# A change to a kernel

A Trainium2 kernel in raw Bass. Each change is traced through the code before it is run; then its result is given, and at the end why.

## The inputs

From the reference program:

~~~python
kernel_name = 'mk_prb_d1_jaxref_r8_3d9be5'
~~~

The reference program's inputs, by name, type and shape:

~~~text
L0_attn_x: float32 [16, 256, 128]
L0_attn_Wq: float32 [8, 8]
L0_attn_Wk: float32 [8, 8]
L0_attn_Wv: float32 [8, 8]
L0_ffn_gate_w: float32 [128, 16]
L0_ffn_gate_b: float32 [16]
L0_ffn_w1: float32 [16, 128, 176]
L0_ffn_b1: float32 [16, 176]
L0_ffn_w3: float32 [16, 128, 176]
L0_ffn_b3: float32 [16, 176]
L0_ffn_w2: float32 [16, 176, 128]
L0_ffn_b2: float32 [16, 128]
L0_ffn_sw1: float32 [128, 352]
L0_ffn_sb1: float32 [352]
L0_ffn_sw3: float32 [128, 352]
L0_ffn_sb3: float32 [352]
L0_ffn_sw2: float32 [352, 128]
L0_ffn_sb2: float32 [128]
~~~

## The kernel

This version passes the check below. Lines that stand in the diff are not repeated here, as marked.

~~~python
import concourse.bass as bass
from concourse import mybir
from contextlib import ExitStack
ALU = mybir.AluOpType
ACT = mybir.ActivationFunctionType
AX = mybir.AxisListType
F32 = mybir.dt.float32
BF16 = mybir.dt.bfloat16
I32 = mybir.dt.int32
U32 = mybir.dt.uint32
P = 128
C, T = 16, 256
N = C * T
NT = N // P
GT = 4
NG = NT // GT
GW = GT * P
H, D = 16, 8
NE, F = 16, 176
FH = F // 2
F2 = 2 * F
# ... lines 22 to 39 stand in the diff
class Chain:
    def __init__(self, eng, sem):
        self.eng, self.sem, self.base, self.n = eng, sem, 0, 0
    def did(self, ins):
        ins.then_inc(self.sem, 1)
        self.n += 1
    def sync(self, ins=None):
        if ins is not None:
            self.did(ins)
        self.eng.wait_ge(self.sem, self.base + self.n)
    def turn(self, start, it, per):
        self.base, self.n = start + it * per, 0
    def after(self, total):
        self.base, self.n = 0, total
def build(nc, d):
    ctx = ExitStack()
    with ctx:
        def sb(name, shape, dt=F32):
            return ctx.enter_context(nc.sbuf_tensor(name, shape, dt))
        def sem(name):
            return ctx.enter_context(nc.semaphore(name))
        xslot = nc.dram_tensor("xslot", (NS * P, ROW), F32).ap()
        ydram = nc.dram_tensor("ydram", (NY, P), F32).ap()
        bdram = nc.dram_tensor("bdram", (3, NBIAS), BF16).ap()
        kc = sb("kc", [P, KW])
        ubf = sb("ubf", [P, P], BF16)
        obf = sb("obf", [P, P], BF16)
# ... lines 67 to 74 stand in the diff
        rstd = sb("rstd", [P, NT])
        xsum = sb("xsum", [P, C])
        wqk = sb("wqk", [P, 3, P])
        wbd = sb("wbd", [P, 3, P])
# ... lines 79 to 85 stand in the diff
        sbc = sb("sbc", [P, NB, 2])
        fw = sb("fw", [P, NS * ROW])
        fill = fw[:, :].rearrange("p (s r) -> p s r", r=ROW)
        w13 = fw[:, 0:NE * F2]
        w2 = fw[0:FH, NE * F2:NE * (F2 + 2 * P)]
        braw = sb("braw", [P, NBIAS // P])
        bres = sb("bres", [P, NBIAS // P])
        bprt = sb("bprt", [P, 3, NBIAS // P], BF16)
        bsp = sb("bsp", [3, NBIAS], BF16)
        Vb = sb("Vb", [P, C, P])
        lg = sb("lg", [P, NT, NE])
# ... lines 97 to 103 stand in the diff
        m2 = sb("m2", [P, NT, NE])
        mbf = sb("mbf", [P, NT, NE], BF16)
        tj = sb("tj", [P, NE, NT])
        gj = sb("gj", [P, NE, NT])
        one = sb("one", [P, NE * NT])
        slot = sb("slot", [P, NT, NE])
        sm = sb("sm", [P, 8, NT])
        se = sb("se", [P, 8, NE])
        ntl = sb("ntl", [P, NE], I32)
        idx = sb("idx", [P, 2, NT], I32)
        ecmp = sb("ecmp", [1, NS, NE])
        emf = sb("emf", [1, NS])
        emi = sb("emi", [1, NS], I32)
# ... lines 117 to 130 stand in the diff
        MX, MX2, R1, R2, SUM, CW1, CW2 = range(7)
        NEX, TLF, PIN, BAS, OFF = range(5)
        ident = kc[:, K_ID:K_ID + P]
        rev_b = kc[:, K_REV:K_REV + NE].rearrange("p (a e) -> p a e", a=1).to_broadcast([P, NT, NE])
        def over_e(col):
            return col.rearrange("p (t a) -> p t a", a=1).to_broadcast([P, NT, NE])
        l_x = [sem(f"l_x{g}") for g in range(NG)]
        x_in = sem("x_in")
        l_kc, l_ws, l_sh, l_w13, l_w2, l_b = (sem(n) for n in ("l_kc", "l_ws", "l_sh", "l_w13", "l_w2", "l_b"))
# ... lines 140 to 180 stand in the diff
            return not fixed or 0 <= j < NS
# ... lines 182 to 187 stand in the diff
                if g == 0:
# ... lines 189 to 196 stand in the diff
            sp.dma_start(sw2[0:96, 2, :], d["sw2"][256:SF, :]).then_inc(l_sh, 16)
            sp.dma_start(sbc[:, 0:2, :], d["sb_a"]).then_inc(l_sh, 16)
            sp.dma_start(sbc[0:96, 2:3, :], d["sb_b"]).then_inc(l_sh, 16)
            for g in range(NG):
                sp.wait_ge(l_x[g], 16)
                sp.sem_inc(x_in, 1)
# ... lines 203 to 215 stand in the diff
                    sp.wait_ge(r_meta, j - UN + 1)
                sp.dma_start(RX[:, u, :], xs_v[j]).then_inc(d_rx[u], 16)
            for u in range(UN):
                load(u, u, None)
            with sp.Fori(0, NS // UN - 1) as it:
                for u in range(UN):
# ... lines 222 to 241 stand in the diff
            def gate():
                pool.sem_inc(p_gate, 1)
            pool.memset(one[:], 1.0)
            ch.did(pool.memset(fw[:, :], 0.0))
            pool.wait_ge(l_kc, 16)
            ch.sync()
            ch.did(pool.tensor_copy(fill[:, :, P:P + 1].bitcast(I32),
                                    kc[:, K_PAD:K_PAD + NS].bitcast(I32).rearrange("p (s a) -> p s a", a=1)))
            ch.did(pool.tensor_copy(XR[:, :, P:P + 1].bitcast(I32),
                                    kc[:, K_TOK:K_TOK + NT].bitcast(I32).rearrange("p (s a) -> p s a", a=1)))
# ... lines 252 to 275 stand in the diff
                    turn = (j + 1) // UN if fixed else None
                    pool.wait_ge(d_rx[v], 16 * (turn + 1) if fixed else j_turn(j, u, 1) * 16 + 16)
                    pool.wait_ge(d_y[v], 16 * turn if fixed else j_turn(j, u, 1) * 16)
                    gate()
                    pool.tensor_copy(meta[:, v, :], RX[:, v, P:ROW]).then_inc(r_meta, 1)
                if has(j - 3, fixed):
                    v = (u - 3) % UN
                    pool.wait_ge(r_y, j - 2)
                    pool.wait_ge(r_meta, j - 2)
                    gate()
# ... lines 286 to 299 stand in the diff
            with dve.Fori(0, NG) as g:
                dve.wait_ge(x_in, g + 1)
# ... lines 302 to 311 stand in the diff
            ch.did(dve.tensor_tensor(mean, me, mo, ALU.add))
            ch.sync(dve.tensor_tensor(var, ve, vo, ALU.add))
            ch.did(dve.tensor_tensor(dm, dm, dm, ALU.mult))
# ... lines 315 to 351 stand in the diff
            dve.tensor_tensor(lg[:], psL, gb[:].rearrange("p (a e) -> p a e", a=1).to_broadcast([P, NT, NE]),
                              ALU.add).then_inc(s_lg, 1)
            mxa = se[:, 6:8, :].rearrange("p a e -> p (a e)")
            ch.did(dve.tensor_reduce(mxa, psS.rearrange("p c r -> p r c"), AX.X, ALU.max))
            dve.wait_ge(s_lg, 1)
            ch.sync(dve.tensor_reduce(sm[:, MX, :], lg[:], AX.X, ALU.max))
            dve.tensor_tensor(ex[:], lg[:], over_e(sm[:, MX, :]), ALU.subtract).then_inc(s_dl, 1)
            dve.tensor_tensor(sd[:], psS, mxa.rearrange("p (a r) -> p a r", a=1).to_broadcast([P, C, 2 * H]),
                              ALU.subtract).then_inc(s_ds, 1)
            def pick(logits, mx, r, m):
                ch.sync(dve.tensor_tensor(eq[:], logits[:], over_e(sm[:, mx, :]), ALU.is_equal))
                ch.sync(dve.tensor_tensor(eq[:], eq[:], rev_b, ALU.mult))
                ch.sync(dve.tensor_reduce(sm[:, r, :], eq[:], AX.X, ALU.max))
                ch.sync(dve.tensor_tensor(m[:], over_e(sm[:, r, :]), rev_b, ALU.is_equal))
            pick(lg, MX, R1, m1)
            ch.sync(dve.scalar_tensor_tensor(out=lg2[:].rearrange("p t e -> p (t e)"), in0=m1[:].rearrange("p t e -> p (t e)"),
                                             scalar=-BIG, in1=lg[:].rearrange("p t e -> p (t e)"), op0=ALU.mult, op1=ALU.add))
            ch.sync(dve.tensor_reduce(sm[:, MX2, :], lg2[:], AX.X, ALU.max))
            pick(lg2, MX2, R2, m2)
            dve.tensor_tensor(mbf[:], m1[:], m2[:], ALU.add).then_inc(s_m, 1)
            dve.wait_ge(s_exg, 1)
            ch.did(dve.tensor_reduce(sm[:, SUM, :], ex[:], AX.X, ALU.add))
            ch.sync(dve.tensor_tensor(eq[:], ex[:], m2[:], ALU.mult))
            ch.did(dve.tensor_reduce(sm[:, CW2, :], eq[:], AX.X, ALU.add))
# ... lines 376 to 381 stand in the diff
            ch.did(dve.tensor_tensor_scan(gjf, one[:], tjf, 0.0, ALU.mult, ALU.add))
            ch.sync(dve.tensor_reduce(se[:, NEX, :], tj[:], AX.X, ALU.add))
            ch.did(dve.tensor_tensor(gj[:], gj[:], tj[:], ALU.subtract))
            ch.sync(dve.tensor_scalar(ntl[:], se[:, NEX, :], 127.0, None, ALU.add))
            ch.sync(dve.tensor_scalar(ntl[:], ntl[:], 7, None, ALU.arith_shift_right))
            ch.sync(dve.tensor_copy(se[:, TLF, :], ntl[:]))
            ch.sync(dve.tensor_tensor_scan(se[:, PIN, :], one[:, 0:NE], se[:, TLF, :], 0.0, ALU.mult, ALU.add))
            ch.sync(dve.tensor_tensor(se[:, BAS, :], se[:, PIN, :], se[:, TLF, :], ALU.subtract))
            ch.sync(dve.scalar_tensor_tensor(out=se[:, OFF, :], in0=se[:, BAS, :], scalar=float(P),
                                             in1=gj[:, :, 0], op0=ALU.mult, op1=ALU.subtract))
            ch.sync(dve.tensor_tensor(slot[:], gj[:].rearrange("p e t -> p t e"),
                                      se[:, OFF:OFF + 1, :].to_broadcast([P, NT, NE]), ALU.add))
            ch.sync(dve.tensor_tensor(slot[:], slot[:], PS[:, 6, :].rearrange("p (t e) -> p t e", e=NE), ALU.add))
            ch.did(dve.tensor_tensor(eq[:], slot[:], m1[:], ALU.mult))
            ch.sync(dve.tensor_tensor(lg2[:], slot[:], m2[:], ALU.mult))
            ch.did(dve.tensor_reduce(sm[:, R1, :], eq[:], AX.X, ALU.add))
            ch.sync(dve.tensor_reduce(sm[:, R2, :], lg2[:], AX.X, ALU.add))
            dve.tensor_copy(idx[:, 0, :], sm[:, R1, :]).then_inc(s_idx, 1)
            dve.tensor_copy(idx[:, 1, :], sm[:, R2, :]).then_inc(s_idx, 1)
            ch.sync(dve.tensor_tensor(
                ecmp[:], kc[0:1, K_TILE:K_TILE + NS].rearrange("p (s a) -> p s a", a=1).to_broadcast([1, NS, NE]),
# ... lines 403 to 414 stand in the diff
                    dve.tensor_tensor(sS[0:m, b, c, :], sS[0:m, b, c, :], sG[0:m, b, c, :], ALU.mult).then_inc(s_sm, 1)
            def add_z(g, b):
# ... lines 417 to 452 stand in the diff
                if has(j - 0, fixed):
                    b = u % 2
                    dve.wait_ge(r_sg, j + 1)
                    dve.wait_ge(r_at, max(j - 1, 0) if fixed else j - 1)
                    dve.tensor_tensor(ra[:, b, :], sg[:, b, :], PS[:, 2 + b, F:F2], ALU.mult).then_inc(r_a, 1)
                if has(j - 2, fixed):
                    b, v = u % 2, (u - 2) % UN
                    dve.wait_ge(r_dn, j - 1)
                    dve.wait_ge(r_meta, j - 1)
                    if not fixed:
                        dve.wait_ge(d_y[v], j_turn(j, u, -2) * 16)
                    elif j - 2 >= UN:
# ... lines 465 to 503 stand in the diff
            act.activation(pr[:].rearrange("p c r -> p (c r)"), sd[:].rearrange("p c r -> p (c r)"), ACT.Exp,
                           scale=float(P) ** -0.5).then_inc(s_exa, 1)
            for q, bank in enumerate((6, 7, 4, 5)):
                act.wait_ge(s_v, q + 1)
                act.activation(Vb[:, GT * q:GT * q + GT, :].rearrange("p c e -> p (c e)"), PS[:, bank, :],
                               ACT.Copy).then_inc(s_vb, 1)
            def gates(g, b, first):
                for c, (_, m) in enumerate(SCH):
                    k = c % 2 if b == 0 else (c + 1) % 2
                    act.wait_ge(s_up, g * NB + c + 1)
                    if not first:
                        act.wait_ge(s_z, g - 1)
                    act.activation(sS[0:m, b, c, :], PS[0:m, k, :], ACT.Silu, bias=sbc[0:m, c, 0:1]).then_inc(s_sg, 1)
                    act.activation(sG[0:m, b, c, :], PS[0:m, 2 + k, :], ACT.Identity, bias=sbc[0:m, c, 1:2]).then_inc(s_sg, 1)
            act.wait_ge(l_sh, 96)
            gates(0, 0, True)
            gates(1, 1, True)
            with act.Fori(1, NG // 2) as it:
                for b in range(2):
                    gates(it * 2 + b, b, False)
            def run(j, u, fixed):
                if has(j + 1, fixed):
                    b = (u + 1) % 2
                    act.wait_ge(r_tp, j + 2)
                    act.wait_ge(r_up, max(j, 0) if fixed else j)
                    act.activation(rxT[:, b, :], PS[:, b, 0:P], ACT.Copy).then_inc(r_xt, 1)
                if has(j, fixed):
                    b = u % 2
                    act.wait_ge(r_up, j + 1)
                    act.wait_ge(r_a, max(j - 1, 0) if fixed else j - 1)
                    act.activation(sg[:, b, :], PS[:, 2 + b, 0:F], ACT.Silu).then_inc(r_sg, 1)
                if has(j - 1, fixed):
                    b = (u - 1) % 2
                    act.wait_ge(r_at, j)
# ... lines 538 to 585 stand in the diff
                    pe.wait_ge(s_lg, 1)
                    pe.wait_ge(s_ds, 1)
                pe.matmul(PS[:, bank, :], kc[:, K_ONE:K_ONE + P], Qv[:, GT * q:GT * q + GT, :].rearrange("p c e -> p (c e)"),
                          start=True, stop=True).then_inc(s_v, 1)
            def up(g, b, first):
                for c, (f, m) in enumerate(SCH):
                    k = c % 2 if b == 0 else (c + 1) % 2
                    n = g * NB + c
                    if not (first and b == 0 and c < 2):
                        pe.wait_ge(s_sg, 2 * n - 2)
                    xv = xnT[:, bass.ds(g * GW, GW)]
                    pe.matmul(PS[0:m, k, :], sw1[:, f:f + m], xv, start=True, stop=True)
                    pe.matmul(PS[0:m, 2 + k, :], sw3[:, f:f + m], xv, start=True, stop=True).then_inc(s_up, 1)
            def down(g, b, first):
                pe.wait_ge(s_sm, g * NB + NB)
# ... lines 601 to 611 stand in the diff
            pe.wait_ge(k_bf, 1)
            pe.wait_ge(s_m, 1)
            pe.wait_ge(s_vb, C // GT)
# ... lines 615 to 620 stand in the diff
                for b in range(2):
                    up(it * 2 + b, b, False)
                for b in range(2):
# ... lines 624 to 637 stand in the diff
                    pe.wait_ge(d_rx[v], 16 * ((j + 1) // UN + 1) if fixed else j_turn(j, u, 1) * 16 + 16)
                    pe.wait_ge(r_xt, max(j, 0) if fixed else j)
# ... lines 640 to 651 stand in the diff
                    pe.wait_ge(r_att, max(j - 2, 0) if fixed else j - 2)
                    pe.transpose(PS[0:FH, 4 + b, 0:P], ra[:, b, 0:FH], ident)
# ... lines 654 to 660 stand in the diff
                    for k in range(2):
# ... lines 662 to 667 stand in the diff
    k = np.zeros((P, KW), np.float32)
    i, j = np.arange(P)[:, None], np.arange(P)[None, :]
    k[:, K_ID:K_ID + P] = i == j
    k[:, K_BLK:K_BLK + P] = i // D == j // D
    k[:, K_U:K_U + P] = i < j
    k[:, K_ONE:K_ONE + P] = 1
    k[:, K_BO:K_BO + H] = i // D == np.arange(H)[None, :]
# ... lines 675 to 681 stand in the diff
def arrays_of(inp):
    import numpy as np
    a = {n: np.asarray(v) for n, v in inp.items()}
    f = "L0_ffn_"
    w13 = np.concatenate([a[f + "w1"], a[f + "w3"]], axis=2)
    b13 = np.concatenate([a[f + "b1"], a[f + "b3"]], axis=1)
    r = {
        "x": a["L0_attn_x"].reshape(N, P),
        "kc": constants(),
# ... lines 691 to 698 stand in the diff
        "w13": w13.transpose(1, 0, 2).reshape(P, NE * F2),
        "w2": a[f + "w2"].reshape(NE, 2, FH, P).transpose(2, 0, 1, 3).reshape(FH, NE * 2 * P),
    }
    return {n: np.ascontiguousarray(v) for n, v in r.items()}
def program(nc, arrays):
    d = {n: nc.dram_tensor(f"in_{n}", v.shape, mybir.dt.from_np(v.dtype), kind="ExternalInput").ap()
         for n, v in arrays.items()}
    d["out"] = nc.dram_tensor("out_0", (N, P), F32, kind="ExternalOutput").ap()
    build(nc, d)
def kernel(**inputs):
    import concourse.bacc as bacc
    from concourse.bass_utils import run_bass_kernel_spmd
    arrays = arrays_of(inputs)
    nc = bacc.Bacc("TRN2", target_bir_lowering=False, num_devices=1)
    program(nc, arrays)
    r = run_bass_kernel_spmd(nc, [{f"in_{n}": v for n, v in arrays.items()}], core_ids=[0])
    return r.results[0]["out_0"].reshape(C, T, P)
~~~

## The check

Each version is built for the chip and then run in the instruction-level simulator with its race detector on. The run must end, and the outputs must be finite and agree with the reference within bounds. A version can fail by a data race, a semaphore race, a deadlock, NaN or inf, wrong values, a read of memory that it has not written, or a refusal by the build. The simulator fills memory that was never written with NaN and refuses most reads of bytes that still belong to an earlier tile.

## Change 1, to the kernel above

~~~diff
--- before.py
+++ after.py
@@ -22,18 +22,21 @@
 SF = 352
 SCH = [(0, 128), (128, 128), (256, 96)]
 NB = len(SCH)
+CT = C // (NG // 2)
 NS = 80
 UN = 8
 ROW = P + 2
+YL = 4
 EPS = 1e-5
 BIG = 3.0e38
-NBIAS = NE * (F2 + P)
+NBIAS = NE * (F2 + P) + P
 K_ID, K_BLK, K_U, K_ONE = 0, 128, 256, 384
 K_BO = 512
 K_REV = K_BO + H
 K_TILE = K_REV + NE
 K_TOK = K_TILE + NS
-K_PAD = K_TOK + NT
+K_TOK2 = K_TOK + NT
+K_PAD = K_TOK2 + NT
 K_EPS = K_PAD + NS
 KW = K_EPS + 2
 NY = 2 * N + NS * P
@@ -67,8 +70,6 @@
         X = sb("X", [P, NT, P])
         XR = sb("XR", [P, NT, ROW])
         xnT = sb("xnT", [P, N])
-        xns = sb("xns", [P, 2, GT, P])
-        xTs = sb("xTs", [P, 2, GW])
         prod = sb("prod", [P, 2, GW])
         st = sb("st", [P, NT, 6])
         mv = sb("mv", [P, 3, NT])
@@ -79,7 +80,6 @@
         mbd = sb("mbd", [P, P])
         gw = sb("gw", [P, NE])
         gb = sb("gb", [P, NE])
-        sb2 = sb("sb2", [P, P])
         sw1 = sb("sw1", [P, SF])
         sw3 = sb("sw3", [P, SF])
         sw2 = sb("sw2", [P, NB, P])
@@ -97,7 +97,8 @@
         ex = sb("ex", [P, NT, NE])
         sd = sb("sd", [P, C, 2 * H])
         pr = sb("pr", [P, C, 2 * H])
-        at = sb("at", [P, 2, 2, P])
+        at = sb("at", [P, CT, 2, P])
+        alt = sb("alt", [P, NT, 2])
         eq = sb("eq", [P, NT, NE])
         lg2 = sb("lg2", [P, NT, NE])
         m1 = sb("m1", [P, NT, NE])
@@ -117,14 +118,14 @@
         sS = sb("sS", [P, 2, NB, GW])
         sG = sb("sG", [P, 2, NB, GW])
         Qv = sG[:].rearrange("p b c w -> p (b c w)")[:, 0:C * P].rearrange("p (c e) -> p c e", c=C)
-        yl = sS[:].rearrange("p b c w -> p (b c w)")[:, 0:4 * GW].rearrange("p (b k w) -> p b k w", b=2, k=2)
-        ob = sS[:].rearrange("p b c w -> p (b c w)")[:, 4 * GW:6 * GW].rearrange("p (b w) -> p b w", b=2)
+        yl = XR[:].rearrange("p t r -> p (t r)")[:, 0:YL * 2 * GW].rearrange("p (b t k e) -> p b t k e", b=YL, k=2, e=P)
+        ob = sS[:].rearrange("p b c w -> p (b c w)")[:, 0:YL * GW].rearrange("p (b w) -> p b w", b=YL)
         RX = sb("RX", [P, UN, ROW])
         meta = sb("meta", [P, UN, 2])
-        xTs_w = xTs[:].rearrange("p b w -> p (b w)")
-        rxT = xTs_w[:, 0:2 * P].rearrange("p (b w) -> p b w", b=2)
-        sg = xTs_w[:, 2 * P:2 * P + 2 * F].rearrange("p (b w) -> p b w", b=2)
-        ra = xTs_w[:, 2 * P + 2 * F:2 * P + 4 * F].rearrange("p (b w) -> p b w", b=2)
+        prod_w = prod[:].rearrange("p b w -> p (b w)")
+        rxT = prod_w[:, 0:2 * P].rearrange("p (b w) -> p b w", b=2)
+        sg = prod_w[:, 2 * P:2 * P + 2 * F].rearrange("p (b w) -> p b w", b=2)
+        ra = prod_w[:, 2 * P + 2 * F:2 * P + 4 * F].rearrange("p (b w) -> p b w", b=2)
         raT = sb("raT", [FH, 2, 2 * P])
         yb = sb("yb", [P, UN, P])
         PS = ctx.enter_context(nc.psum_tensor("PS", [P, 8, 512], F32))
@@ -140,41 +141,38 @@
         cd, ca, cp = sem("cd"), sem("ca"), sem("cp")
         k_bf, k_wbd, k_mbd, k_bprt = sem("k_bf"), sem("k_wbd"), sem("k_mbd"), sem("k_bprt")
         d_bst, d_bld, d_fill = sem("d_bst"), sem("d_bld"), sem("d_fill")
-        s_var, s_std, s_xn, s_xr, s_tp, s_xt, s_xc = (sem(n) for n in ("s_var", "s_std", "s_xn", "s_xr", "s_tp", "s_xt", "s_xc"))
+        s_st, s_var, s_std, s_xn, s_tp, s_xt = (sem(n) for n in ("s_st", "s_var", "s_std", "s_xn", "s_tp", "s_xt"))
         s_y, s_pr, s_sc = sem("s_y"), sem("s_pr"), sem("s_sc")
         s_lg, s_dl, s_ds, s_exg, s_exa, s_q, s_v, s_vb = (sem(n) for n in ("s_lg", "s_dl", "s_ds", "s_exg", "s_exa", "s_q", "s_v", "s_vb"))
         s_m, s_rk, s_em, s_idx, s_cw = (sem(n) for n in ("s_m", "s_rk", "s_em", "s_idx", "s_cw"))
         s_up, s_sg, s_sm, s_z, s_za = (sem(n) for n in ("s_up", "s_sg", "s_sm", "s_z", "s_za"))
-        s_at, s_ax, s_x2 = sem("s_at"), sem("s_ax"), sem("s_x2")
-        d_sc = [sem("d_sc0"), sem("d_sc1")]
+        s_at, s_ax = sem("s_at"), sem("s_ax")
+        d_sc = [[sem(f"d_sc{k}{h}") for h in range(2)] for k in range(2)]
         d_rx = [sem(f"d_rx{u}") for u in range(UN)]
         d_y = [sem(f"d_y{u}") for u in range(UN)]
         r_meta, r_tp, r_xt, r_up, r_sg, r_a, r_at, r_att, r_dn, r_y = (
             sem(n) for n in ("r_meta", "r_tp", "r_xt", "r_up", "r_sg", "r_a", "r_at", "r_att", "r_dn", "r_y"))
-        d_yl = [sem("d_yl0"), sem("d_yl1")]
-        d_o = [sem("d_o0"), sem("d_o1")]
+        d_yl = [sem(f"d_yl{b}") for b in range(YL)]
+        d_o = [sem(f"d_o{b}") for b in range(YL)]
         p_gate = sem("p_gate")
         s_f1, s_f2 = sem("s_f1"), sem("s_f2")
         x_v = d["x"].rearrange("(t p) e -> p t e", p=P)
         out_v = d["out"].rearrange("(t p) e -> p t e", p=P)
-        y_v = ydram[0:2 * N, :].rearrange("(k t p) e -> k p t e", k=2, p=P)
+        y_v = ydram[0:2 * N, :].rearrange("(p t k) e -> p t k e", t=NT, k=2)
         xs_v = xslot.rearrange("(s p) r -> s p r", p=P)
         def j_turn(j, u, ahead):
             return loop_it[0] + (u + ahead) // UN
         loop_it = [None]
-        def steps(eng, run, chain=None, per=0):
+        def steps(eng, run, top=None):
             turns = (NS - 4) // UN
             for j in range(-1, 3 + UN):
                 run(j, j, True)
-            start = chain.n if chain else 0
             with eng.Fori(1, turns) as it:
                 loop_it[0] = it
-                if chain:
-                    chain.turn(start, it, per)
+                if top:
+                    top(it)
                 for u in range(3, 3 + UN):
                     run(it * UN + u, u, False)
-            if chain:
-                chain.after(start + turns * per)
             for j in range(3 + turns * UN, NS + 4):
                 run(j, j, True)
         def has(j, fixed):
@@ -182,6 +180,7 @@
         block = ctx.enter_context(nc.Block())
         @block.sync
         def _(sp):
+            sp.dma_start(braw[:], d["biases"]).then_inc(l_b, 16)
             sp.dma_start(kc[:], d["kc"]).then_inc(l_kc, 16)
             for g in range(NG):
                 sp.dma_start(X[:, g * GT:(g + 1) * GT, :], x_v[:, g * GT:(g + 1) * GT, :]).then_inc(l_x[g], 16)
@@ -189,8 +188,6 @@
                     sp.dma_start(wqk[:].rearrange("p a b -> p (a b)"), d["wqk"]).then_inc(l_ws, 16)
                     sp.dma_start(gw[:], d["gate_w"]).then_inc(l_ws, 16)
                     sp.dma_start(gb[:], d["gate_b"].to_broadcast([P, NE])).then_inc(l_ws, 16)
-                    sp.dma_start(sb2[:], d["sb2"].to_broadcast([P, P])).then_inc(l_ws, 16)
-                    sp.dma_start(braw[:], d["biases"]).then_inc(l_b, 16)
             sp.dma_start(sw1[:], d["sw1"]).then_inc(l_sh, 16)
             sp.dma_start(sw3[:], d["sw3"]).then_inc(l_sh, 16)
             sp.dma_start(sw2[:, 0:2, :], d["sw2"][0:256, :].rearrange("(c p) n -> p c n", p=P)).then_inc(l_sh, 16)
@@ -203,13 +200,9 @@
             sp.wait_ge(d_fill, 16)
             sp.dma_start(w13, d["w13"]).then_inc(l_w13, 16)
             sp.dma_start(w2, d["w2"]).then_inc(l_w2, 16)
-            sp.wait_ge(k_bprt, 1)
-            for k in range(3):
-                sp.dma_start(bdram[k].rearrange("(p w) -> p w", p=P), bprt[:, k, :]).then_inc(d_bst, 16)
-            sp.wait_ge(d_bst, 48)
-            sp.dma_start(bsp[:], bdram).then_inc(d_bld, 16)
-            sp.wait_ge(d_sc[0], 16 * NT)
-            sp.wait_ge(d_sc[1], 16 * NT)
+            for k in range(2):
+                for h in range(2):
+                    sp.wait_ge(d_sc[k][h], 16 * (NT // 2))
             def load(j, u, turn):
                 if turn is not None:
                     sp.wait_ge(r_tp, j - UN + 1)
@@ -222,20 +215,16 @@
                     load((it + 1) * UN + u, u, it)
             for u in range(UN):
                 sp.wait_ge(d_y[u], 16 * (NS // UN))
-            def fetch(g, b, first):
-                if not first:
-                    sp.wait_ge(s_f2, g - 1)
-                sp.dma_start(yl[:, b, 0, :].rearrange("p (t e) -> p t e", t=GT),
-                             y_v[0][:, bass.ds(g * GT, GT), :]).then_inc(d_yl[b], 16)
-                sp.dma_start(yl[:, b, 1, :].rearrange("p (t e) -> p t e", t=GT),
-                             y_v[1][:, bass.ds(g * GT, GT), :]).then_inc(d_yl[b], 16)
-            fetch(0, 0, True)
-            fetch(1, 1, True)
-            with sp.Fori(0, NG // 2 - 1) as it:
-                for b in range(2):
-                    fetch(it * 2 + 2 + b, b, False)
-            for b in range(2):
-                sp.wait_ge(d_o[b], 16 * (NG // 2))
+            def fetch(g, b):
+                sp.dma_start(yl[:, b], y_v[:, bass.ds(g * GT, GT), :, :]).then_inc(d_yl[b], 16)
+            for b in range(YL):
+                fetch(b, b)
+            with sp.Fori(0, NG // YL - 1) as it:
+                for b in range(YL):
+                    sp.wait_ge(s_f2, it * YL + b + 1)
+                    fetch(it * YL + YL + b, b)
+            for b in range(YL):
+                sp.wait_ge(d_o[b], 16 * (NG // YL))
         @block.gpsimd
         def _(pool):
             ch = Chain(pool, cp)
@@ -252,24 +241,24 @@
             ch.sync()
             pool.dma_start(xslot.rearrange("(p s) r -> p (s r)", p=P),
                            fw[:, :]).then_inc(d_fill, 16)
-            with pool.Fori(0, NG // 2) as it:
-                for b in range(2):
-                    g = it * 2 + b
-                    pool.wait_ge(s_xn, g + 1)
-                    pool.tensor_copy(XR[:, bass.ds(g * GT, GT), 0:P], xns[:, b]).then_inc(s_xr, 1)
-                    pool.wait_ge(s_xt, 2 * g + 2)
-                    pool.tensor_copy(xnT[:, bass.ds(g * GW, GW)], xTs[:, b]).then_inc(s_xc, 1)
+            ch.did(pool.tensor_copy(alt[:, :, 0:1].bitcast(I32),
+                                    kc[:, K_TOK2:K_TOK2 + NT].bitcast(I32).rearrange("p (s a) -> p s a", a=1)))
+            pool.wait_ge(s_xt, 2 * NG)
+            pool.wait_ge(k_wbd, 1)
             pool.tensor_tensor(Qv, xsum[:].rearrange("p (c a) -> p c a", a=1).to_broadcast([P, C, P]),
                                wbd[:, 2:3, :].to_broadcast([P, C, P]), ALU.mult).then_inc(s_q, 1)
-            pool.tensor_tensor(X[:], X[:], sb2[:].rearrange("p (a e) -> p a e", a=1).to_broadcast([P, NT, P]),
-                               ALU.add).then_inc(s_x2, 1)
             pool.wait_ge(d_fill, 16)
             pool.wait_ge(s_idx, 2)
+            pool.wait_ge(s_cw, 2)
             for k in range(2):
-                pool.wait_ge(s_cw, k + 1)
-                for t in range(NT):
-                    pool.indirect_dma_start(xslot, bass.IndirectOffsetOnAxis(ap=idx[:, k, t:t + 1], axis=0),
-                                            XR[:, t, :], None).then_inc(d_sc[k], 16)
+                for h in range(2):
+                    half = slice(h * NT // 2, (h + 1) * NT // 2)
+                    if k == 1:
+                        pool.wait_ge(d_sc[0][h], 16 * (NT // 2))
+                        ch.sync(pool.tensor_copy(XR[:, half, P:ROW], alt[:, half, :]))
+                    for t in range(half.start, half.stop):
+                        pool.indirect_dma_start(xslot, bass.IndirectOffsetOnAxis(ap=idx[:, k, t:t + 1], axis=0),
+                                                XR[:, t, :], None).then_inc(d_sc[k][h], 16)
             def run(j, u, fixed):
                 if has(j + 1, fixed):
                     v = (u + 1) % UN
@@ -286,14 +275,15 @@
                     pool.indirect_dma_start(ydram, bass.IndirectOffsetOnAxis(ap=meta[:, v, 0:1].bitcast(I32), axis=0),
                                             yb[:, v, :], None).then_inc(d_y[v], 16)
             steps(pool, run)
-            with pool.Fori(0, NG // 2) as it:
-                for b in range(2):
-                    g = it * 2 + b
-                    pool.wait_ge(d_yl[b], it * 32 + 32)
-                    pool.tensor_tensor(yl[:, b, 0, :], yl[:, b, 0, :], yl[:, b, 1, :], ALU.add).then_inc(s_f1, 1)
         @block.vector
         def _(dve):
             ch = Chain(dve, cd)
+            dve.wait_ge(l_b, 16)
+            ch.sync(dve.tensor_copy(bprt[:, 0, :], braw[:]))
+            ch.sync(dve.tensor_tensor(bres[:], braw[:], bprt[:, 0, :], ALU.subtract))
+            ch.sync(dve.tensor_copy(bprt[:, 1, :], bres[:]))
+            ch.sync(dve.tensor_tensor(bres[:], bres[:], bprt[:, 1, :], ALU.subtract))
+            dve.tensor_copy(bprt[:, 2, :], bres[:]).then_inc(k_bprt, 1)
             dve.wait_ge(l_kc, 16)
             dve.tensor_copy(ubf[:], kc[:, K_U:K_U + P])
             dve.tensor_copy(obf[:], kc[:, K_ONE:K_ONE + P]).then_inc(k_bf, 1)
@@ -302,10 +292,8 @@
                 for t in range(GT):
                     ins = dve.bn_stats(st[:, bass.ds(g * GT + t, 1), :].rearrange("p a s -> p (a s)"),
                                        X[:, bass.ds(g * GT + t, 1), :].rearrange("p a s -> p (a s)"))
-                ch.turn(0, g, 1)
-                ch.did(ins)
-            ch.after(NG)
-            ch.sync()
+                ins.then_inc(s_st, 1)
+            dve.wait_ge(s_st, NG)
             me, mo, ve, vo = (st[:, :, k] for k in (1, 4, 2, 5))
             mean, var, dm = mv[:, 0, :], mv[:, 1, :], mv[:, 2, :]
             ch.did(dve.tensor_tensor(dm, me, mo, ALU.subtract))
@@ -315,37 +303,26 @@
             ch.did(dve.tensor_scalar(mean, mean, 0.5, None, ALU.mult))
             ch.sync(dve.tensor_scalar(var, var, 1.0 / P, None, ALU.mult))
             dve.scalar_tensor_tensor(out=var, in0=dm, scalar=0.25, in1=var, op0=ALU.mult, op1=ALU.add).then_inc(s_var, 1)
-            dve.wait_ge(l_ws, 64)
+            dve.wait_ge(l_ws, 48)
             dve.tensor_tensor(wbd[:], wqk[:], kc[:, K_BLK:K_BLK + P].rearrange("p (a b) -> p a b", a=1)
                               .to_broadcast([P, 3, P]), ALU.mult).then_inc(k_wbd, 1)
             dve.wait_ge(s_std, 1)
             ch.sync(dve.reciprocal(rstd[:], rstd[:]))
-            def norm(g, b, first):
-                if not first:
-                    dve.wait_ge(s_tp, g - 1)
-                    dve.wait_ge(s_xr, g - 1)
-                for t in range(GT):
-                    ins = dve.tensor_scalar(
-                        xns[:, b, t, :], X[:, bass.ds(g * GT + t, 1), :].rearrange("p a s -> p (a s)"),
-                        mv[:, 0, bass.ds(g * GT + t, 1)],
-                        rstd[:, bass.ds(g * GT + t, 1)], ALU.subtract, ALU.mult)
+            def norm(g):
+                for t in range(g * GT, (g + 1) * GT):
+                    ins = dve.tensor_scalar(XR[:, t, 0:P], X[:, t, :], mean[:, t:t + 1], rstd[:, t:t + 1],
+                                            ALU.subtract, ALU.mult)
                 ins.then_inc(s_xn, 1)
-            def products(g, b, first):
+            norm(0)
+            norm(1)
+            for g in range(NG):
+                if g + 2 < NG:
+                    norm(g + 2)
                 dve.wait_ge(s_y, g + 1)
-                if not first:
+                if g >= 2:
                     dve.wait_ge(s_sc, g - 1)
-                dve.tensor_tensor(prod[:, b, :], PS[:, 2 + b, :], xTs[:, b, :], ALU.mult).then_inc(s_pr, 1)
-            norm(0, 0, True)
-            norm(1, 1, True)
-            for b in range(2):
-                norm(2 + b, b, False)
-                products(b, b, True)
-            with dve.Fori(1, NG // 2 - 1) as it:
-                for b in range(2):
-                    norm(it * 2 + 2 + b, b, False)
-                    products(it * 2 + b, b, False)
-            for b in range(2):
-                products(NG - 2 + b, b, False)
+                dve.tensor_tensor(prod[:, g % 2, :], PS[:, 2 + g % 2, :], xnT[:, g * GW:(g + 1) * GW],
+                                  ALU.mult).then_inc(s_pr, 1)
             dve.wait_ge(s_sc, NG)
             psL = PS[:, 4, :].rearrange("p (t e) -> p t e", e=NE)
             psS = PS[:, 5, :].rearrange("p (c r) -> p c r", c=C)
@@ -376,6 +353,8 @@
             ch.sync(dve.reciprocal(sm[:, CW1, :], sm[:, SUM, :]))
             ch.did(dve.tensor_tensor(sm[:, CW2, :], sm[:, CW2, :], sm[:, CW1, :], ALU.mult))
             dve.tensor_copy(XR[:, :, P + 1:P + 2], sm[:, CW1, :].rearrange("p (t a) -> p t a", a=1)).then_inc(s_cw, 1)
+            ch.sync()
+            dve.tensor_copy(alt[:, :, 1:2], sm[:, CW2, :].rearrange("p (t a) -> p t a", a=1)).then_inc(s_cw, 1)
             dve.wait_ge(s_rk, 1)
             ch.sync(dve.tensor_copy(tj[:], PS[:, 7, :].rearrange("p (t e) -> p e t", e=NE)))
             tjf, gjf = tj[:].rearrange("p e t -> p (e t)"), gj[:].rearrange("p e t -> p (e t)")
@@ -403,12 +382,6 @@
                 se[0:1, PIN:PIN + 1, :].to_broadcast([1, NS, NE]), ALU.is_ge))
             ch.sync(dve.tensor_reduce(emf[:], ecmp[:], AX.X, ALU.add))
             dve.tensor_scalar(emi[:], emf[:], float(NE - 1), None, ALU.min).then_inc(s_em, 1)
-            dve.wait_ge(l_b, 16)
-            ch.sync(dve.tensor_copy(bprt[:, 0, :], braw[:]))
-            ch.sync(dve.tensor_tensor(bres[:], braw[:], bprt[:, 0, :], ALU.subtract))
-            ch.sync(dve.tensor_copy(bprt[:, 1, :], bres[:]))
-            ch.sync(dve.tensor_tensor(bres[:], bres[:], bprt[:, 1, :], ALU.subtract))
-            dve.tensor_copy(bprt[:, 2, :], bres[:]).then_inc(k_bprt, 1)
             def gated(g, b):
                 for c, (_, m) in enumerate(SCH):
                     dve.wait_ge(s_sg, 2 * (g * NB + c) + 2)
@@ -417,36 +390,34 @@
                 dve.wait_ge(s_z, g + 1)
                 v = X[:, bass.ds(g * GT, GT), :].rearrange("p t e -> p (t e)")
                 dve.tensor_tensor(v, PS[:, 4 + b, :], v, ALU.add).then_inc(s_za, 1)
+            def attend(part):
+                for k in range(CT):
+                    c = part * CT + k
+                    prv = pr[:, bass.ds(c, 1), :].rearrange("p a (b h) -> p (a b) h", b=2).rearrange(
+                        "p b (h a) -> p b h a", a=1).to_broadcast([P, 2, H, D])
+                    vbv = Vb[:, bass.ds(c, 1), :].rearrange("p a (h e) -> p a h e", h=H).to_broadcast([P, 2, H, D])
+                    ins = dve.tensor_tensor(at[:, k].rearrange("p b (h e) -> p b h e", h=H), prv, vbv, ALU.mult)
+                ins.then_inc(s_at, 1)
+                dve.wait_ge(s_at, part + 1)
+                xv = X[:, bass.ds(part * CT * 2, CT * 2), :].rearrange("p t e -> p (t e)")
+                dve.tensor_tensor(xv, xv, at[:].rearrange("p k b e -> p (k b e)"), ALU.add).then_inc(s_ax, 1)
             gated(0, 0)
             gated(1, 1)
-            dve.wait_ge(s_x2, 1)
-            add_z(0, 0)
-            add_z(1, 1)
-            dve.wait_ge(d_sc[0], 16 * NT)
-            rowno = XR[:, :, P:P + 1].bitcast(I32)
-            ch.did(dve.tensor_scalar(rowno, rowno, N, None, ALU.add))
-            dve.wait_ge(cd, ch.n)
-            dve.tensor_copy(XR[:, :, P + 1:P + 2], sm[:, CW2, :].rearrange("p (t a) -> p t a", a=1)).then_inc(s_cw, 1)
             dve.wait_ge(s_exa, 1)
-            asum = se[:, 4:6, :].rearrange("p a e -> p (a e)")
+            asum = se[:, 6:8, :].rearrange("p a e -> p (a e)")
             ch.sync(dve.tensor_reduce(asum, pr[:].rearrange("p c r -> p r c"), AX.X, ALU.add))
             ch.sync(dve.reciprocal(asum, asum))
             ch.sync(dve.tensor_tensor(pr[:], pr[:], asum.rearrange("p (a r) -> p a r", a=1).to_broadcast([P, C, 2 * H]), ALU.mult))
             dve.wait_ge(s_vb, C // GT)
-            dve.wait_ge(s_za, 2)
-            start = ch.n
-            with dve.Fori(0, C) as c:
-                ch.turn(start, c, 2)
-                prv = pr[:, bass.ds(c, 1), :].rearrange("p a (b h) -> p (a b) h", b=2).rearrange(
-                    "p b (h a) -> p b h a", a=1).to_broadcast([P, 2, H, D])
-                vbv = Vb[:, bass.ds(c, 1), :].rearrange("p a (h e) -> p a h e", h=H).to_broadcast([P, 2, H, D])
-                ch.sync(dve.tensor_tensor(at[:, 0].rearrange("p b (h e) -> p b h e", h=H), prv, vbv, ALU.mult))
-                xv = X[:, bass.ds(c * 2, 2), :]
-                ch.sync(dve.tensor_tensor(xv, xv, at[:, 0], ALU.add))
-            ch.after(start + 2 * C)
+            attend(0)
+            dve.wait_ge(s_ax, 1)
+            add_z(0, 0)
+            add_z(1, 1)
             with dve.Fori(1, NG // 2) as it:
                 for b in range(2):
                     gated(it * 2 + b, b)
+                attend(it)
+                dve.wait_ge(s_ax, it + 1)
                 for b in range(2):
                     add_z(it * 2 + b, b)
             def run(j, u, fixed):
@@ -465,39 +436,37 @@
                         dve.wait_ge(d_y[v], 16 * ((j - 2) // UN))
                     dve.tensor_scalar(yb[:, v, :], PS[:, 6 + b, 0:P], meta[:, v, 1:2], None, ALU.mult).then_inc(r_y, 1)
             steps(dve, run)
-            def close(it, first):
-                for b in range(2):
-                    g = it * 2 + b
-                    dve.wait_ge(s_f1, g + 1)
-                    if not first:
-                        dve.wait_ge(d_o[b], it * 16)
-                    dve.tensor_tensor(ob[:, b, :], yl[:, b, 0, :],
-                                      X[:, bass.ds(g * GT, GT), :].rearrange("p t e -> p (t e)"), ALU.add).then_inc(s_f2, 1)
-            close(0, True)
-            with dve.Fori(1, NG // 2) as it:
-                close(it, False)
+            def close(g, b, it):
+                dve.wait_ge(d_yl[b], it * 16 + 16)
+                if not isinstance(it, int):
+                    dve.wait_ge(d_o[b], it * 16)
+                o = ob[:, b].rearrange("p (t e) -> p t e", t=GT)
+                dve.tensor_tensor(o, yl[:, b, :, 0, :], X[:, bass.ds(g * GT, GT), :], ALU.add).then_inc(s_f1, 1)
+                dve.wait_ge(s_f1, g + 1)
+                dve.tensor_tensor(o, o, yl[:, b, :, 1, :], ALU.add).then_inc(s_f2, 1)
+            for b in range(YL):
+                close(b, b, 0)
+            with dve.Fori(1, NG // YL) as it:
+                for b in range(YL):
+                    close(it * YL + b, b, it)
         @block.scalar
         def _(act):
+            act.wait_ge(k_bprt, 1)
+            for k in range(3):
+                act.dma_start(bdram[k].rearrange("(p w) -> p w", p=P), bprt[:, k, :]).then_inc(d_bst, 16)
+            act.wait_ge(d_bst, 48)
+            act.dma_start(bsp[:], bdram).then_inc(d_bld, 16)
             act.wait_ge(s_var, 1)
             act.wait_ge(l_kc, 16)
             act.activation(rstd[:], mv[:, 1, :], ACT.Sqrt,
                            bias=kc[:, K_EPS:K_EPS + 1]).then_inc(s_std, 1)
             act.wait_ge(k_mbd, 1)
             act.activation(mbd[:], PS[:, 6, 0:P], ACT.Copy).then_inc(k_mbd, 1)
-            def out_xt(g, b, first):
+            for g in range(NG):
                 act.wait_ge(s_tp, g + 1)
-                if not first:
-                    act.wait_ge(s_y, g - 1)
-                    act.wait_ge(s_pr, g - 1)
-                    act.wait_ge(s_xc, g - 1)
                 for k in range(2):
-                    act.activation(xTs[:, b, k * T:(k + 1) * T], PS[:, b, k * T:(k + 1) * T], ACT.Copy,
-                                   accum_out=xsum[:, bass.ds(g * 2 + k, 1)]).then_inc(s_xt, 1)
-            out_xt(0, 0, True)
-            out_xt(1, 1, True)
-            with act.Fori(1, NG // 2) as it:
-                for b in range(2):
-                    out_xt(it * 2 + b, b, False)
+                    act.activation(xnT[:, g * GW + k * T:g * GW + (k + 1) * T], PS[:, g % 2, k * T:(k + 1) * T],
+                                   ACT.Copy, accum_out=xsum[:, 2 * g + k:2 * g + k + 1]).then_inc(s_xt, 1)
             act.wait_ge(s_dl, 1)
             act.activation(ex[:].rearrange("p t e -> p (t e)"), ex[:].rearrange("p t e -> p (t e)"), ACT.Exp).then_inc(s_exg, 1)
             act.wait_ge(s_ds, 1)
@@ -538,48 +507,46 @@
                     act.wait_ge(r_dn, max(j - 2, 0) if fixed else j - 2)
                     act.activation(raT[:, b, :], PS[0:FH, 4 + b, 0:2 * P], ACT.Copy).then_inc(r_att, 1)
             steps(act, run)
-            with act.Fori(0, NG // 2) as it:
-                for b in range(2):
-                    g = it * 2 + b
+            with act.Fori(0, NG // YL) as it:
+                for b in range(YL):
+                    g = it * YL + b
                     act.wait_ge(s_f2, g + 1)
                     act.dma_start(out_v[:, bass.ds(g * GT, GT), :], ob[:, b, :].rearrange("p (t e) -> p t e", t=GT)).then_inc(d_o[b], 16)
         @block.tensor
         def _(pe):
             pe.wait_ge(k_wbd, 1)
             pe.matmul(PS[:, 6, 0:P], wbd[:, 0, :], wbd[:, 1, :], start=True, stop=True).then_inc(k_mbd, 1)
-            pe.wait_ge(l_ws, 64)
+            pe.wait_ge(l_ws, 48)
             pe.wait_ge(k_mbd, 2)
-            def turn(g, b, first):
+            def turn(g):
                 pe.wait_ge(s_xn, g + 1)
-                if not first:
+                if g >= 2:
                     pe.wait_ge(s_xt, 2 * g - 2)
                 for t in range(GT):
-                    ins = pe.transpose(PS[:, b, t * P:(t + 1) * P], xns[:, b, t, :], ident)
+                    ins = pe.transpose(PS[:, g % 2, t * P:(t + 1) * P], XR[:, g * GT + t, 0:P], ident)
                 ins.then_inc(s_tp, 1)
-            def project(g, b, first):
+            def project(g):
                 pe.wait_ge(s_xt, 2 * g + 2)
-                if not first:
+                if g >= 2:
                     pe.wait_ge(s_pr, g - 1)
-                for t in range(GT):
-                    pe.matmul(PS[:, 4, bass.ds((g * GT + t) * NE, NE)], xTs[:, b, t * P:(t + 1) * P], gw[:],
-                              start=True, stop=True)
-                pe.matmul(PS[:, 2 + b, :], mbd[:], xTs[:, b, :], start=True, stop=True).then_inc(s_y, 1)
-            def scores(g, b):
+                pe.matmul(PS[:, 2 + g % 2, :], mbd[:], xnT[:, g * GW:(g + 1) * GW], start=True, stop=True).then_inc(s_y, 1)
+                for t in range(g * GT, (g + 1) * GT):
+                    pe.matmul(PS[:, 4, t * NE:(t + 1) * NE], xnT[:, t * P:(t + 1) * P], gw[:], start=True, stop=True)
+            def scores(g):
                 pe.wait_ge(s_pr, g + 1)
                 for t in range(GT):
-                    ins = pe.matmul(PS[:, 5, bass.ds((g * GT + t) * H, H)], prod[:, b, t * P:(t + 1) * P],
+                    ins = pe.matmul(PS[:, 5, (g * GT + t) * H:(g * GT + t + 1) * H], prod[:, g % 2, t * P:(t + 1) * P],
                                     kc[:, K_BO:K_BO + H], start=True, stop=True)
                 ins.then_inc(s_sc, 1)
-            def groups(it, first):
-                for b in range(2):
-                    turn(it * 2 + b, b, first)
-                for b in range(2):
-                    project(it * 2 + b, b, first)
-                for b in range(2):
-                    scores(it * 2 + b, b)
-            groups(0, True)
-            with pe.Fori(1, NG // 2) as it:
-                groups(it, False)
+            turn(0)
+            turn(1)
+            for g in range(NG):
+                project(g)
+                if g + 2 < NG:
+                    turn(g + 2)
+                if g >= 1:
+                    scores(g - 1)
+            scores(NG - 1)
             pe.wait_ge(s_q, 1)
             for q, bank in enumerate((6, 7, 4, 5)):
                 if bank == 4:
@@ -601,11 +568,11 @@
                 if not first:
                     pe.wait_ge(s_za, g - 1)
                 for t in range(GT):
+                    zt = PS[:, 4 + b, t * P:(t + 1) * P]
+                    pe.matmul(zt, obf[0:3, :], bsp[:, NBIAS - P:NBIAS], start=True, stop=False)
                     for c, (_, m) in enumerate(SCH):
-                        ins = pe.matmul(PS[:, 4 + b, t * P:(t + 1) * P], sS[0:m, b, c, t * P:(t + 1) * P],
-                                        sw2[0:m, c, :], start=(c == 0), stop=(c == NB - 1))
+                        ins = pe.matmul(zt, sS[0:m, b, c, t * P:(t + 1) * P], sw2[0:m, c, :], start=False, stop=(c == NB - 1))
                 ins.then_inc(s_z, 1)
-            pe.wait_ge(s_xc, NG)
             pe.wait_ge(l_sh, 96)
             up(0, 0, True)
             up(1, 1, True)
@@ -615,6 +582,7 @@
             mk = mbf[:].rearrange("p t e -> p (t e)")
             pe.matmul(PS[:, 6, :], ubf[:], mk, start=True, stop=True)
             pe.matmul(PS[:, 7, :], obf[:], mk, start=True, stop=True).then_inc(s_rk, 1)
+            pe.wait_ge(d_bld, 16)
             down(0, 0, True)
             down(1, 1, True)
             with pe.Fori(1, NG // 2) as it:
@@ -624,14 +592,15 @@
                     down(it * 2 + b, b, False)
             pe.wait_ge(l_w13, 16)
             pe.wait_ge(l_w2, 16)
-            pe.wait_ge(d_bld, 16)
             pe.wait_ge(s_em, 1)
             pe.wait_ge(s_sg, 2 * NG * NB)
             pe.wait_ge(s_za, NG)
-            def expert(j):
-                if isinstance(j, int):
-                    return pe.value_load(emi[0:1, j:j + 1], min_val=0, max_val=NE - 1)
-                return pe.value_load(emi[0:1, bass.ds(j, 1)], min_val=0, max_val=NE - 1)
+            held = [pe.alloc_register(f"expert{v}") for v in range(UN)]
+            def read_expert(j, u):
+                at = slice(j, j + 1) if isinstance(j, int) else bass.ds(j, 1)
+                pe.reg_load(held[u % UN], emi[0:1, at])
+            def expert(u):
+                return pe.snap(held[u % UN], min_val=0, max_val=NE - 1)
             def run(j, u, fixed):
                 if has(j + 1, fixed):
                     b, v = (u + 1) % 2, (u + 1) % UN
@@ -640,12 +609,14 @@
                     pe.transpose(PS[:, b, 0:P], RX[:, v, 0:P], ident).then_inc(r_tp, 1)
                 if has(j, fixed):
                     b = u % 2
-                    e = expert(j)
+                    e = expert(u)
                     pe.wait_ge(r_xt, j + 1)
                     pe.wait_ge(r_a, max(j - 1, 0) if fixed else j - 1)
                     pe.matmul(PS[:, 2 + b, 0:F2], obf[0:3, :], bsp[:, bass.ds(e * F2, F2)], start=True, stop=False)
                     pe.matmul(PS[:, 2 + b, 0:F2], rxT[:, b, :], w13[:, bass.ds(e * F2, F2)], start=False,
                               stop=True).then_inc(r_up, 1)
+                    if has(j + 1, fixed):
+                        read_expert(j + 1, u + 1)
                 if has(j - 1, fixed):
                     b = (u - 1) % 2
                     pe.wait_ge(r_a, j)
@@ -654,7 +625,7 @@
                     pe.transpose(PS[0:FH, 4 + b, P:2 * P], ra[:, b, FH:F], ident).then_inc(r_at, 1)
                 if has(j - 2, fixed):
                     b = u % 2
-                    e = expert(j - 2)
+                    e = expert(u - 2)
                     pe.wait_ge(r_att, j - 1)
                     pe.wait_ge(r_y, max(j - 3, 0) if fixed else j - 3)
                     pe.matmul(PS[:, 6 + b, 0:P], obf[0:3, :], bsp[:, bass.ds(e * P + NE * F2, P)], start=True, stop=False)
@@ -662,6 +633,7 @@
                         ins = pe.matmul(PS[:, 6 + b, 0:P], raT[:, b, k * P:(k + 1) * P],
                                         w2[:, bass.ds(e * 2 * P + k * P, P)], start=False, stop=(k == 1))
                     ins.then_inc(r_dn, 1)
+            read_expert(0, 0)
             steps(pe, run)
 def constants():
     import numpy as np
@@ -675,7 +647,8 @@
     k[:, K_REV:K_REV + NE] = NE - np.arange(NE)
     k[:, K_TILE:K_TILE + NS] = np.arange(NS)
     kb = k.view(np.int32)
-    kb[:, K_TOK:K_TOK + NT] = i + P * np.arange(NT)[None, :]
+    kb[:, K_TOK:K_TOK + NT] = (i * NT + np.arange(NT)[None, :]) * 2
+    kb[:, K_TOK2:K_TOK2 + NT] = kb[:, K_TOK:K_TOK + NT] + 1
     kb[:, K_PAD:K_PAD + NS] = 2 * N + i * NS + np.arange(NS)[None, :]
     k[:, K_EPS] = EPS
     return k
@@ -691,8 +664,7 @@
         "wqk": np.concatenate([np.tile(a["L0_attn_Wq"], (H, H)), np.tile(a["L0_attn_Wk"], (H, H)),
                                np.tile(a["L0_attn_Wv"].T, (H, H))], axis=1),
         "gate_w": a[f + "gate_w"], "gate_b": a[f + "gate_b"].reshape(1, NE),
-        "sb2": a[f + "sb2"].reshape(1, P),
-        "biases": np.concatenate([b13.reshape(-1), a[f + "b2"].reshape(-1)]).reshape(P, NBIAS // P),
+        "biases": np.concatenate([b13.reshape(-1), a[f + "b2"].reshape(-1), a[f + "sb2"]]).reshape(P, NBIAS // P),
         "sw1": a[f + "sw1"], "sw3": a[f + "sw3"], "sw2": a[f + "sw2"],
         "sb_a": np.stack([a[f + "sb1"][:256].reshape(2, P).T, a[f + "sb3"][:256].reshape(2, P).T], axis=2),
         "sb_b": np.stack([a[f + "sb1"][256:], a[f + "sb3"][256:]], axis=1)[:, None, :],
~~~

### Trace

1. Hunks, in order.
- Constants: `CT`=4, `YL`=4, `NBIAS`=7808, `K_TOK2`.
- `xns`, `xTs`, `sb2` go; `at` grows to [P,4,2,P]; `alt` is new.
- `yl` moves onto `XR`, `ob` onto `sS`, and `rxT`/`sg`/`ra` onto `prod`.
- Semaphores: `s_st`, four `d_sc`, four `d_yl`, four `d_o`; `y_v` becomes `(p t k)`.
- SP: `braw` first, `l_ws` totals 48, one-DMA `fetch`.
- Pool: `alt` token copy, new `Qv` waits, scatter in halves, final add removed.
- DVE: `bprt` first, `norm` into `XR`, `attend`, `close`.
- ACT: bias DMAs, direct `xnT` writes.
- PE: unrolled `turn`/`project`/`scores`, bias matmul in `down`, held registers.
- Host: token numbering; `sb2` joins `biases`.

2. Counts and space. SP prints three `l_ws` loads, 48, matching both waits. 7808/128=61. `at` grows 3 KiB, while `xns` and `xTs` free 8 KiB. `yl` needs 4·2·512=4096 floats of `XR`'s 32·130=4160. The `prod` aliases need 256+704=960 of 1024. Semaphores grow by about six; 256 exist.

3. Bias chain. `l_b`→DVE `bprt`→`k_bprt`→three ACT stores (`d_bst` 48)→load (`d_bld`). PE waits `d_bld` before the first `down`. `obf` is covered by the printed `pe.wait_ge(k_bf, 1)`. DVE waits only on `l_b`, so no cycle forms.

4. Statistics. `ins.then_inc(s_st, 1)` fires once per trip; `wait_ge(s_st, 8)` precedes the reads of `st`. `ch` counted five syncs before the loop and counts nothing inside, so `base` 0 stays valid. In `norm`, `rstd` is behind `ch.sync(dve.reciprocal...)`. `mean` is covered by the sync on the `var` scale.

5. `XR` writers. Before the scatter Pool writes column 128, DVE writes columns 0:128 and 129; the bytes are disjoint. PE's `turn(g)` waits `s_xn`≥g+1. The scatter reads all columns after `s_idx` 2 and `s_cw` 2, which DVE raises long after its waits on `s_y`, downstream of `s_xn`.

6. Front pipeline. PE order: turn0, turn1, project0, turn2, project1, turn3, scores0, … `turn(2)` overwrites bank 0 after `s_xt`≥2, ACT's two copies of group 0. `project(2)` overwrites bank 2 after `s_pr`≥1. DVE g=2 waits `s_y` 3 and `s_sc` 1; scores0 precedes project2 on PE and needs only `s_pr` 1. At g=7 DVE waits `s_sc` 6; scores5 is issued in trip 6. DVE's read of `xnT` follows `s_y`, which follows `s_xt`. No wait is unreachable.

7. Gate matmuls now come after the `s_y` increment. Does DVE read bank 4 too early? It waits `s_sc` 8, raised by `scores(7)`, issued after `project(7)`. The Trainium skill, "TensorE: Matmul & The Clock Gate", states that matmuls complete in program order, so bank 4 is finished. Each gate matmul is its own start/stop group.

8. Removed `pe.wait_ge(s_xc, NG)`: `project(7)` already waited `s_xt` 16, covering `up`'s `xnT` reads. Pool's `Qv` waits `s_xt` 16 for `xsum` and `k_wbd` for `wbd`.

9. `down` groups. Per t, a `start=True` bias matmul on 128 output partitions is followed by three accumulating ones. The group closes before the next t clears the bank's bits; clearing leaves data intact. Both bias operands start at partition 0 and are bf16.

10. `alt`. Pool writes column 0 under `ch.did`; DVE writes column 1 after `ch.sync()` on the CW2 product and signals `s_cw` 2. Pool then copies `alt[:, half, :]` into `XR` at k=1, h=0. Is Pool's own earlier write of `alt` ordered before that read? `ch.sync(ins)` waits after the copy, not before. Between lie waits on `s_xt`, `k_wbd`, `d_fill`, `s_idx`, `s_cw`, `d_sc[0][0]`. None is on `cp`. An indirect route exists: the later Pool instruction `Qv` raises `s_q`; PE waits `s_q`, then issues the `s_rk` matmul; DVE waits `s_rk` before `s_idx`; Pool waits `s_idx`. The Trainium skill, "GPSIMD Engine Reference", says each core serves its own 16 partitions, finishes its share of one instruction before the next, and an instruction completes when all eight cores are done. So `s_q` implies the `alt` write, and writer and reader share partitions. The edge holds only through that chain.

11. The same copy moves column 0 as F32 without `.bitcast(I32)`. Token numbers 1..8191 as int32 bits are fp32 subnormals. Would the copy flush them? The printed `pool.tensor_copy(meta[:, v, :], RX[:, v, P:ROW])` moves such bits as F32, and the scatter targets depend on them surviving, which shows this engine and opcode preserve them in the simulator. None is a NaN pattern.

12. Scatter halves. The copy into `XR[:, half, P:ROW]` waits `d_sc[0][h]`≥256, all 16 reads of that half. In-flight k=0 reads of the other half touch other rows. `ch.sync` precedes the k=1 DMAs. SP waits all four at 256 before loading `RX`. Token rows (p·32+t)·2+k match `(p t k)`; pads start at 8192.

13. `attend`. `attend(part)` covers c=4·part..4·part+3, rows 8·part..8·part+7, equal to groups 2·part and 2·part+1. `at` writes end with `s_at`; the add waits part+1. `add_z` follows `s_ax`. The next `attend` rewrites `at` after `s_ax`≥it was waited. Trip it=3 reaches row 31. `X` was last read by `norm`, long signalled. `asum` now reuses `se[:, 6:8]`; `mxa`'s last read raised `s_ds`, then ACT `s_exa`, waited just before. Deadlock: `add_z(0)` needs `down(0)`, needing `s_sm` 3, already raised by `gated`.

14. `prod` aliases. ACT's first `rxT` write waits `r_tp`, issued on PE after `scores(7)` read `prod`. DVE's `ra` write follows `r_sg`, later still.

15. Registers. `read_expert(0, 0)` follows `s_em`. Step j loads `held[(u+1)%8]` after `expert(u)`; `expert(u-2)` reads a slot loaded three steps earlier and not rewritten for eight. The loop covers j=11..74, with j≡u mod 8. At j=79 `has(80)` is false. Inside the loop a slot is snapped before and after its reload in trace order, always through `snap`; the value needed is the current register content in every case.

16. Tail. `fetch` writes `XR` after SP's `d_sc` waits; PE's reads of `XR` ended before `s_xt`. Refetch waits `s_f2`≥b+1. `close` waits `d_yl[b]` 16, then 32, and `d_o[b]` 16 in trip 1; `s_f1` orders the two adds. `ob` over `sS`: PE's last `down` read raised `s_z` 8, waited in `add_z(7)`. `X` from `add_z(7)`: PE waits `s_za` 8, then `r_dn` reaches DVE. SP ends on `d_o[b]` 32. The SBUF side `yl[:, b]` is one contiguous 1024-float run.

17. Weighing. No step found a fault certain on any schedule. The riskiest new access is Pool's read of `alt`, closed only by `pool.wait_ge(s_idx, 2)` through `s_q`; a race report is possible there if that chain is not credited. Next come the eight held registers at build time. The forecast is a pass.

Verdict before the run: it passes the check (chance of passing: 66 in 100).

### Result

The version failed with a data race.

~~~text
RaceCondition: Single-core race (core 0)
WRITE(sS) without proper synchronization with prior op READ(sS) that updates d_o0 to 16, but this WRITE only waited on d_o0 >= 0. The prior op is SDMA packets on HWDGE queue of Activation (qActDynamicHW) engines 0,1,2,3,4,5,6,7,8,9,10,11,12,13,14,15 (#4 on engine 0).
Prior Instruction I-1753 : ACT DMACopy out=[dt.float32@out_0_set:R[Activation_tmp_1751][[128, 128], [16384, 4], [1, 128]], R64[Activation_bcreg1_lo:Activation_bcreg1_hi]] in=[dt.float32@sS_set:[[3072, 128], [128, 4], [1, 128]], R64[Activation_bcreg1_lo:Activation_bcreg1_hi]] queue=qActDynamicHW mode=Copy oob_is_err=True cce_op=AluOpType.bypass single_packet=False ant_dge_precooked=True  update:S[d_o0]+=16
Current Instruction I-1350 : DVE TensorTensor wait:S[d_yl0]>=32 out=[dt.float32@sS_set:[[3072, 128], [1, 512]]] in=[dt.float32@XR_set:[[4160, 128], [256, 4], [1, 128]], dt.float32@X_set+2048:[[4096, 128], [1, 512]]] op=AluOpType.add  update:S[s_f1]++1
~~~

## Trying a fix

DVE instruction I-1350 rewrites `ob` slot 0 (on `sS`) while ACT's output DMA of group 0, which brings `d_o0` to 16, may still read it. The write waited for `d_yl0` 32 and reads `X` at +2048 = 4·`GT`·`P`, so it is `close` of group 4, with `it` = 1. Both numbers are constants: `NG // YL` is 2, `dve.Fori(1, NG // YL)` makes one trip, and its index evidently arrives as a plain 1. The change's `if not isinstance(it, int):` therefore skips `dve.wait_ge(d_o[b], it * 16)`; step 16 took that wait as present. The repair must wait for 16 in all four slots. An unconditional wait does so and is trivially met at 0. The other printed type test, in `read_expert`, only selects a slice form.

~~~diff
--- before.py
+++ after.py
@@ -439,6 +439,5 @@
             def close(g, b, it):
                 dve.wait_ge(d_yl[b], it * 16 + 16)
-                if not isinstance(it, int):
-                    dve.wait_ge(d_o[b], it * 16)
+                dve.wait_ge(d_o[b], it * 16)
                 o = ob[:, b].rearrange("p (t e) -> p t e", t=GT)
                 dve.tensor_tensor(o, yl[:, b, :, 0, :], X[:, bass.ds(g * GT, GT), :], ALU.add).then_inc(s_f1, 1)
~~~

Groups 0 to 3 now wait for `d_o[b]` 0, which holds at once, and groups 4 to 7 wait for 16, when the earlier output DMA has finished reading. ACT issues that DMA after `s_f2` of the earlier group, so no cycle forms. The second DMA's increment follows the wait. No space or count changes. The fault lay in the tail, so little remains hidden except wrong values, such as from `alt` or the held registers. Chance of passing: 88 in 100.

The patched version passed the check.

The pass confirms the cause: only the guard line went, so it was what kept the wait for 16 out. The patch cures the fault; DVE now holds each slot's rewrite until that slot's store is complete. The added waits for 0 order nothing, and no overlap that was safe and no part of the change is given up. The values agreed in the simulator; the patched version was not run on a chip.

## Why change 1 failed

`close(0, 0, 0)` writes `ob[:, 0]` and raises `s_f2` to 1. That one value releases both ACT's store of the slot and SP's refetch into `yl[:, 0]`. The refetch's completion therefore says nothing about the store.

The rule is in the Trainium skill, "DMA: Bandwidth & Descriptors": the ordering that a kernel author has is a DMA's completion semaphore at its full increment. Without that wait a chip could store group 4's partial sums into group 0's rows, depending on timing (not run).

The kernel before the change was protected by a flag: `close(it, first)` skipped the wait only for `close(0, True)`, and its loop `dve.Fori(1, NG // 2)` made three trips.

The trace in hindsight. Step 16 went wrong: "`close` waits `d_yl[b]` 16, then 32, and `d_o[b]` 16 in trip 1". It never quoted the guard `if not isinstance(it, int)` and took `it` for a register in this `Fori`. The diff showed `if not first` replaced by a type test, and `NG // YL` = 2 leaving one trip. Tracing the case without the wait would have found only `d_yl[b]`, which `s_f2` releases alongside the store. Step 17 ranked other risks first.

Smaller slips:
- Step 1: `ob` does not move onto `sS`. It lay there before, and only its range and its number of slots change.
- Step 2: `at` grows 2 KiB (2048 to 4096 bytes), not 3, and semaphores grow by four, not six.
- Step 4: `ch` counts four syncs before the loop, not five.

The `alt` read (step 10) and the held registers (step 15) stand unchanged in the patched version, and the simulator did not object to them.

To carry over. When a wait is guarded by the Python type of a loop variable, compute the trip count of every `Fori` that reaches it and trace the buffer reuse with the wait absent. A one-trip loop may hand over an int.
